# A change to a kernel

A Trainium2 kernel in raw Bass. Each change is traced through the code before it is run; then its result is given, and at the end why.

## The inputs

From the reference program:

~~~python
kernel_name = 'mk_flamingo_gated_d1_seqx_r4_30bc59'
~~~

The reference program's inputs, by name, type and shape:

~~~text
x: float32 [32, 112, 512]
ctx_2048: float32 [32, 375, 512]
mask_BxS2_bk0: bool [32, 375]
g_xattn: float32 [1]
g_ffn: float32 [1]
L0_ffn_Wg: float32 [512, 8]
L0_ffn_W: float32 [8, 512, 512]
L0_ffn_b: float32 [8, 512]
~~~

## The kernel

This version passes the check below. Parts that the changes do not touch are left out, as marked.

~~~python
from contextlib import ExitStack
import concourse.bass as bass
from concourse import mybir
F32 = mybir.dt.float32
F32R = mybir.dt.float32r
BF16 = mybir.dt.bfloat16
I32 = mybir.dt.int32
U32 = mybir.dt.uint32
U8 = mybir.dt.uint8
ALU = mybir.AluOpType
ACT = mybir.ActivationFunctionType
AX = mybir.AxisListType
P = 128
EPS = 1e-5
MASKED = -float(2**104)
TURN = 4
class Stage:
    def __init__(self, eng, name, shift):
        self.eng, self.reg = eng, eng.alloc_register(name)
        eng.reg_mov(self.reg, TURN + shift + 1)
    def number(self, j):
        return j.at + 1 if j.turn is None else self.eng.snap(self.reg)
    def begin(self, j):
        if j.turn is not None:
            self.eng.reg_add(self.reg, self.reg, 1)
class Count:
    def __init__(self, at, turn=None):
        self.at, self.turn = at, turn
    def plus(self, n):
        return Count(self.at + n, self.turn)
    def times(self, factor, more=0):
        if self.turn is None:
            return factor * self.at + more
        return self.turn * (factor * TURN) + (factor * self.at + more)
    def rounds(self, slots):
        if self.turn is None:
            return self.at // slots
        return self.turn * (TURN // slots) + self.at // slots
    def slot(self, slots):
        return self.at % slots
    def at_least(self, n):
        least = self.at if self.turn is None else TURN + self.at
        assert self.turn is None or least >= n
        return least >= n
    def within(self, n):
        return self.turn is not None or 0 <= self.at < n
def loop_end(last):
    return (last - 4) // TURN * TURN
def run(eng, first, last, body, loop_from=TURN):
    loop_to = loop_end(last)
    for n in range(first, loop_from):
        body(Count(n))
    with eng.Fori(loop_from // TURN, loop_to // TURN) as turn:
        for at in range(TURN):
            body(Count(at, turn))
    for n in range(loop_to, last):
        body(Count(n))
def build(nc, x, ctx, mask, g_attn, g_ffn, w_gate, w_exp, b_exp, out):
    B, S, D = x.shape
    M = ctx.shape[1]
    E = w_gate.shape[1]
    N = B * S
    KC = D // P
    MC = 3
    MP = M // MC
    ME = M + M % 2
    SCALE = 1.0 / float(D) ** 0.5
    REGION = 4096
    TILES = (N + E * (P - 1)) // P
    TAIL = loop_end(B + 2)
    SNAP = TAIL - 2
    EARLY = -(-(SNAP * S - E * (P - 1)) // P) // TURN * TURN
    NO_TOKEN = N
    LIST = E * REGION + P
    FILL = 64
# ... lines 76 to 78 left out
    mid = nc.dram_tensor("mid_rows", (N + 1, D), F32, kind="Internal").ap()
    mask_rows = nc.dram_tensor("mask_rows", (B, M), BF16, kind="Internal").ap()
    lst = nc.dram_tensor("token_list", (LIST, 4), F32, kind="Internal").ap()
    with ExitStack() as stack:
        def sb(name, shape, dt=F32):
            return stack.enter_context(nc.sbuf_tensor(name, shape, dt))
        def ps(name):
            return stack.enter_context(nc.psum_tensor(name, [P, 512], F32))
        def sem(name):
            return stack.enter_context(nc.semaphore(name))
        ident = sb("ident", [P, P])
        ones = sb("ones", [P, P])
        ones_bf = sb("ones_bf", [P, P], BF16)
        before = sb("before", [P, P], BF16)
# ... lines 93 to 98 left out
        upto = sb("upto", [1, E, E])
        tile_no = sb("tile_no", [1, TILES - EARLY, E])
        tile_row = sb("tile_row", [1, TILES - EARLY])
        unused = sb("unused", [P, FILL, 4])
        zeros = sb("zeros", [1, P])
        w_raw = sb("w_raw", [P, 2, D])
        w_hi = sb("w_hi", [P, E * KC * D], F32R)
        w_lo = sb("w_lo", [P, E * KC * D], F32R)
        wg_sb = sb("wg_sb", [P, KC, E])
        b_part = [sb(f"b_part{i}", [E * KC, P], BF16) for i in range(3)]
        b_rows = sb("b_rows", [3 * E, D], BF16)
        mask_u8 = sb("mask_u8", [B, M], U8)
        mask_add = sb("mask_add", [B, M], BF16)
        mask_row = sb("mask_row", [1, 4, M], BF16)
        any_valid = sb("any_valid", [B, 1])
        any_diag = sb("any_diag", [B, B])
        gate_in = sb("gate_in", [P, 2])
        gate_th = sb("gate_th", [P, 2])
        gv = sb("gv", [P, B])
        x_sb = sb("x_sb", [S, 4, D])
        ctx_sb = sb("ctx_sb", [P, 4, MC, D])
        xn = sb("xn", [S, D])
        xnT_hi = sb("xnT_hi", [P, KC, S], F32R)
        xnT_lo = sb("xnT_lo", [P, KC, S], F32R)
        ctxT_hi = sb("ctxT_hi", [P, KC, ME], F32R)
        ctxT_lo = sb("ctxT_lo", [P, KC, ME], F32R)
        pr = sb("pr", [S, M])
        prT = sb("prT", [MP, MC, S])
        x2 = sb("x2", [S, D])
        xn2 = sb("xn2", [S, D])
        b_raw, b_rest = xn2[0:E * KC, 0:P], [xn2[0:E * KC, (i + 1) * P:(i + 2) * P] for i in range(2)]
        xn2T = sb("xn2T", [P, KC, S])
        st1 = sb("st1", [S, 2, 6])
        mv1 = sb("mv1", [S, 2, 2])
        ve1 = sb("ve1", [S, 2, 2])
        ln1 = sb("ln1", [S, 2, 2])
        st2 = sb("st2", [S, 2, 6])
        mv2 = sb("mv2", [S, 2, 2])
        ve2 = sb("ve2", [S, 2, 1])
        nmax = sb("nmax", [S, 2])
# ... lines 139 to 141 left out
        rscale = sb("rscale", [S, 2])
        lmax = sb("lmax", [S, 1])
        lsh = sb("lsh", [S, 2, E])
        lexp = sb("lexp", [S, E])
# ... lines 146 to 155 left out
        pay = sb("pay", [S, 4, 4])
# ... lines 157 to 181 left out
        score_ps = [ps("score_ps0"), ps("score_ps1")]
        read_ps = ps("read_ps")
        prob_ps = ps("prob_ps")
        xT_ps = prob_ps
        x2T_ps = ps("x2T_ps")
        small_ps = ps("small_ps")
        lg_ps = small_ps[0:S, P:P + E]
        rank_ps = small_ps[0:S, P + E:P + 2 * E]
        valid_ps = small_ps[:, 256:256 + B]
        count_ps = prob_ps[0:1, KC * S:KC * S + E]
        row_ps = ctx_ps
        prT_last = ctx_sb[0:MP, 0, 2, 0:MC * S].rearrange("p (c s) -> p c s", c=MC)
        read_last_ps = score_ps[(B - 2) % 2]
        def weights_of(j):
            return prT_last if j.turn is None and j.at == B - 1 else prT
        def read_out_of(j):
            return read_last_ps if j.turn is None and j.at == B - 1 else read_ps
        y_ps = score_ps
        gate_ld, wg_ld, b_ld, mask_ld = sem("gate_ld"), sem("wg_ld"), sem("b_ld"), sem("mask_ld")
# ... lines 201 to 206 left out
        mid_st = [sem(f"mid_st{i}") for i in range(2)]
# ... lines 208 to 214 left out
        set_dve, any_ok, valid_mm, th_ok, gv_ok = (sem(n) for n in ("set_dve", "any_ok", "valid_mm", "th_ok", "gv_ok"))
        st1_ok, mv1_ok, ve1_ok, rs1_ok, nm1_ok, xn_ok = (
            sem(n) for n in ("st1_ok", "mv1_ok", "ve1_ok", "rs1_ok", "nm1_ok", "xn_ok"))
        xnT_mm, xnT_ok = sem("xnT_mm"), sem("xnT_ok")
        ctxT_mm = sem("ctxT_mm")
        ctxT_hi_ok, ctxT_ok = sem("ctxT_hi_ok"), sem("ctxT_ok")
        xnT_hi_ok = sem("xnT_hi_ok")
        score_mm, max_ok, nbias_ok, pr_ok = sem("score_mm"), sem("max_ok"), sem("nbias_ok"), sem("pr_ok")
        prT_mm, prT_ok, read_mm = sem("prT_mm"), sem("prT_ok"), sem("read_mm")
        rinv_ok, rscale_ok, x2_ok = sem("rinv_ok"), sem("rscale_ok"), sem("x2_ok")
        st2_ok, mv2_ok, ve2_ok, rs2_ok, xn2_ok, id_ok = (
            sem(n) for n in ("st2_ok", "mv2_ok", "ve2_ok", "rs2_ok", "xn2_ok", "id_ok"))
        xn2T_mm, xn2T_ok, lg_mm = sem("xn2T_mm"), sem("xn2T_ok"), sem("lg_mm")
        lmax_ok, lsh_ok, lsum_ok, key_ok, kmax_ok, hot_ok = (
            sem(n) for n in ("lmax_ok", "lsh_ok", "lsum_ok", "key_ok", "kmax_ok", "hot_ok"))
        linv_ok, scale_ok, rank_mm, acc_ok, posm_ok, posf_ok, pos_ok = (
            sem(n) for n in ("linv_ok", "scale_ok", "rank_mm", "acc_ok", "posm_ok", "posf_ok", "pos_ok"))
        count_mm, count_ok, early_map_step, late_map_step, early_map_ok, late_map_ok = (
            sem(n) for n in ("count_mm", "count_ok", "early_map_step", "late_map_step", "early_map_ok", "late_map_ok"))
        rnT_hi_ok = sem("rnT_hi_ok")
        take_ok, put_ok, rn_ok, rnT_mm, rnT_ok, y_mm, y_ok = (
            sem(n) for n in ("take_ok", "put_ok", "rn_ok", "rnT_mm", "rnT_ok", "y_mm", "y_ok"))
        CONSTS = 16
        block = stack.enter_context(nc.Block())
        def make_map(eng, step, ok, late, part):
# ... lines 240 to 258 left out
            else:
# ... lines 260 to 267 left out
                if not late:
                    step(eng.tensor_scalar(cum_cut[:, 1:E + 1], cum[:, :], float(EARLY), None, ALU.min))
                    eng.tensor_tensor(done[:, 0:E], cum_cut[:, 1:E + 1], cum_cut[:, 0:E], ALU.subtract).then_inc(ok, 1)
        @block.sync
        def _(sp):
            def load(j):
                sp.dma_start(x_sb[:, j.slot(4), :], x_rows[bass.ds(j.times(S), S), :]).then_inc(x_ld[j.slot(4)], 16)
                sp.dma_start(ctx_sb[0:MP, j.slot(4), :, :],
                             ctx[bass.ds(j.times(1), 1), :, :].rearrange("o (c p) d -> p (o c) d", c=MC)
                             ).then_inc(ctx_ld[j.slot(4)], 16)
            def load_mask(j):
                sp.dma_start(mask_row[:, j.slot(4), :], mask_rows[bass.ds(j.times(1), 1), :]
                             ).then_inc(mask_in[j.slot(4)], 16)
            def load_w(w):
                sp.dma_start(w_raw[:, w.slot(2), :], w_exp[bass.ds(w.times(P), P), :]).then_inc(w_ld[w.slot(2)], 16)
            sp.dma_start(mask_u8[:, :], mask).then_inc(mask_ld, 16)
            load(Count(0))
            sp.dma_start(gate_in[:, 0:1], g_attn.rearrange("(a b) -> a b", a=1).to_broadcast([P, 1])).then_inc(gate_ld, 16)
            sp.dma_start(gate_in[:, 1:2], g_ffn.rearrange("(a b) -> a b", a=1).to_broadcast([P, 1])).then_inc(gate_ld, 16)
            load(Count(1))
            sp.wait_ge(mask_ok, 2)
            sp.dma_start(mask_rows, mask_add[:, :]).then_inc(mask_mv, 16)
            sp.wait_ge(mask_mv, 16)
            for j in range(4):
                load_mask(Count(j))
            sp.dma_start(wg_sb[:, :, :], w_gate.rearrange("(k p) e -> p k e", p=P)).then_inc(wg_ld, 16)
            sp.dma_start(b_raw, b_exp.rearrange("e (c f) -> (e c) f", f=P)).then_inc(b_ld, 16)
            load_w(Count(0))
            load(Count(2))
# ... lines 297 to 304 left out
            sp.dma_start(mid[N:N + 1, :].rearrange("o (k p) -> o k p", p=P),
                         zeros[:, :].rearrange("o (k p) -> o k p", k=1).to_broadcast([1, KC, P])).then_inc(zero_st, 16)
            for i in range(3):
                sp.wait_ge(b_ok, (1, 3, 5)[i])
                sp.dma_start(b_rows[i * E:(i + 1) * E, :].rearrange("e (k p) -> e k p", p=P), b_part[i][:, :]
                             ).then_inc(b_mv, 16)
            def batch(i):
                if i.plus(2).within(B):
                    sp.wait_ge(w_lo_ok, i.times(1, 1))
                    load_w(i.plus(2))
                sp.wait_ge(x2_ok, i.times(1, 1))
                sp.dma_start(mid[bass.ds(i.times(S), S), :], x2[:, :]).then_inc(mid_st[i.slot(2)], 16)
                if i.plus(4).within(B):
                    load(i.plus(4))
                    load_mask(i.plus(4))
            run(sp, 0, B - 2, batch)
            def load_list(t):
                base = sp.value_load(tile_base[0:1, bass.ds(t.times(1), 1)], min_val=0, max_val=LIST - P)
                if t.at_least(4):
                    sp.wait_ge(take_ok, t.times(1, -3))
                sp.dma_start(li[:, bass.ds(t.times(1), 1), :].rearrange("p o c -> p (o c)"), lst[bass.ds(base, P), :]
                             ).then_inc(list_ld[t.slot(4)], 16)
# ... lines 327 to 335 left out
            for s in range(2):
                sp.wait_ge(mid_st[s], 16 * (B // 2))
            for s in range(4):
                sp.wait_ge(list_st[s], 16 * (B // 4))
# ... lines 340 to 344 left out
        def _(pool):
            pool.memset(ident[:, :], 0.0).then_inc(const, 1)
            pool.memset(ones_bf[:, :], 1.0).then_inc(const, 1)
            pool.memset(ones[:, :], 1.0).then_inc(const, 1)
            if ME > M:
                pool.memset(ctxT_hi[:, :, M:ME].bitcast(F32), 0.0).then_inc(pad_ok, 1)
# ... lines 351 to 360 left out
            def split(w):
                pool.tensor_tensor(w_lo[:, bass.ds(w.times(D), D)], w_raw[:, w.slot(2), :],
                                   w_hi[:, bass.ds(w.times(D), D)].bitcast(F32), ALU.subtract).then_inc(w_lo_ok, 1)
            def stats1(j):
                a = j.slot(2)
                if j.at_least(2):
                    pool.wait_ge(xn_ok, j.times(1, -1))
                pool.wait_ge(mv1_ok, j.times(1, 1))
                pool.tensor_tensor(ve1[:, a, 0:1], mv1[:, a, 1:2], eps[0:S, :], ALU.add).then_inc(ve1_ok, 1)
                pool.tensor_tensor(ve1[:, a, 1:2], mv1[:, a, 0:1], minus[0:S, :], ALU.mult).then_inc(ve1_ok, 1)
                pool.wait_ge(ve1_ok, j.times(2, 1))
                pool.tensor_tensor(ln1[:, a, 0:1], ve1[:, a, 0:1], half[0:S, :], ALU.pow).then_inc(rs1_ok, 1)
                pool.wait_ge(ve1_ok, j.times(2, 2))
                pool.wait_ge(rs1_ok, j.times(1, 1))
                pool.tensor_tensor(ln1[:, a, 1:2], ve1[:, a, 1:2], ln1[:, a, 0:1], ALU.mult).then_inc(nm1_ok, 1)
            def name(j):
                b = j.slot(4)
                if j.at_least(4):
                    pool.wait_ge(list_st[b], j.rounds(4) * 16)
                pool.tensor_copy(pay[:, b, 0:1], token_ids[0:S, bass.ds(j.times(1), 1)]).then_inc(id_ok, 1)
            def stats2(j):
                a, b = j.slot(2), j.slot(4)
                w = j.plus(1)
                pool.wait_ge(mv2_ok, j.times(1, 1))
                pool.tensor_tensor(ve2[:, a, :], mv2[:, a, 1:2], eps[0:S, :], ALU.add).then_inc(ve2_ok, 1)
                pool.tensor_copy(pay[:, b, 3:4], mv2[:, a, 0:1])
                if w.within(B):
                    pool.wait_ge(w_ld[w.slot(2)], w.rounds(2) * 16 + 16)
                    pool.wait_ge(w_hi_ok, w.times(1, 1))
                pool.wait_ge(ve2_ok, j.times(1, 1))
                pool.tensor_tensor(pay[:, b, 2:3], ve2[:, a, :], half[0:S, :], ALU.pow).then_inc(rs2_ok, 1)
                if w.within(B):
                    split(w)
            def file(j):
                now = filing.number(j)
                pool.wait_ge(pos_ok, now)
                pool.wait_ge(scale_ok, now)
                filing.begin(j)
                pool.indirect_dma_start(lst, bass.IndirectOffsetOnAxis(pos[:, j.slot(4):j.slot(4) + 1], 0),
                                        pay[:, j.slot(4), :], None).then_inc(list_st[j.slot(4)], 16)
            pool.iota(token_ids[:, :], [[S, B]], base=0, channel_multiplier=1).then_inc(const, 1)
            pool.memset(zeros[:, :], 0.0).then_inc(zero_ok, 1)
# ... lines 403 to 420 left out
            def late_constants():
                pool.memset(b_pick[:, :, :], 0.0).then_inc(pick_ok, 1)
                for i in range(3):
                    pool.wait_ge(pick_ok, i + 1)
                    pool.affine_select(out=b_pick[:, :, :], in_=b_pick[:, :, :], compare_op=ALU.not_equal, fill=1.0,
                                       base=-E * i, pattern=[[-1, E], [0, P]], channel_multiplier=1).then_inc(pick_ok, 1)
                pool.memset(unused[:, :, :], 0.0).then_inc(fill_ok, 1)
                pool.wait_ge(fill_ok, 1)
                pool.memset(unused[:, :, 0:1], float(NO_TOKEN)).then_inc(fill_ok, 1)
            def batch(i):
                at = i.at if i.turn is None else 0
                if i.plus(-1).within(B):
                    stats2(i.plus(-1))
                elif i.within(B):
                    pool.wait_ge(w_ld[i.slot(2)], 16)
                    pool.wait_ge(w_hi_ok, 1)
                    split(i)
                if at in (B - 1, B + 1):
                    tile(Count(-2 if at == B - 1 else 1))
                if i.plus(-2).within(B):
                    if i.plus(-2).at == 0 and i.turn is None:
                        pool.wait_ge(fill_st, 32)
                    file(i.plus(-2))
                if i.within(B):
                    name(i)
                if i.plus(3).within(B):
                    stats1(i.plus(3))
                if at == -3:
                    late_constants()
            def gather(t):
# ... lines 451 to 454 left out
                elif t.at == 0:
                    for s in range(2):
                        pool.wait_ge(mid_st[s], 16 * (SNAP // 2))
                if not t.at_least(4):
                    pool.wait_ge(read_mm, B - 3 + t.at)
# ... lines 460 to 462 left out
                pool.indirect_dma_start(rows[:, b, :], None, source,
                                        bass.IndirectOffsetOnAxis(take[:, b:b + 1], 0)).then_inc(row_ld[b], 16)
            def scatter(t):
                b = t.slot(4)
                now = scattering.number(t)
                pool.wait_ge(put_ok, now)
                pool.wait_ge(y_ok, now)
                scattering.begin(t)
                pool.indirect_dma_start(out, bass.IndirectOffsetOnAxis(put[:, b:b + 1], 0), res[:, b, :], None,
                                        bounds_check=N - 1, oob_is_err=False).then_inc(out_st[b], 16)
            def tile(i):
                if i.plus(4).within(TILES):
                    gather(i.plus(4))
                if i.within(TILES):
                    scatter(i)
            def batch_and_tiles(i):
                batch(i)
                at = i.at if i.turn is None else 0
                if at == B - 2:
                    tile(Count(-4))
                    tile(Count(-3))
                if at == B:
                    tile(Count(-1))
                    tile(Count(0))
            run(pool, -3, B + 2, batch_and_tiles)
            pool.wait_ge(zero_st, 16)
            for s in range(2):
                pool.wait_ge(mid_st[s], 16 * (B // 2))
            run(pool, 2, TILES, tile)
        @block.scalar
        def _(act):
            act.wait_ge(gate_ld, 32)
            act.activation(gate_th[:, :], gate_in[:, :], ACT.Tanh).then_inc(th_ok, 1)
            def ctx_part(j, k):
                act.wait_ge(ctxT_mm, j.times(4, k + 1))
                if k == 0 and j.at_least(1):
                    act.wait_ge(score_mm, j.times(1))
                act.activation(ctxT_hi[:, k, 0:M], ctx_ps[k % 2][:, 0:M], ACT.Copy).then_inc(ctxT_hi_ok, 1)
            def tile(t):
                act.wait_ge(rnT_mm, t.times(1, 1))
                if t.at_least(2):
                    act.wait_ge(y_mm, t.times(1, -1))
                act.activation(rnT_hi[:, t.slot(2), :], row_ps[t.slot(2)][:, :], ACT.Copy).then_inc(rnT_hi_ok, 1)
            def weights(j):
                a = j.slot(2)
                act.wait_ge(nbias_ok, j.times(1, 1))
                if j.at_least(1):
                    act.wait_ge(prT_mm, j.times(1))
                if j.at_least(2):
                    act.wait_ge(rinv_ok, j.times(1, -1))
                act.activation(pr[:, :], score_ps[a][0:S, 0:M], ACT.Exp, bias=nbias[:, a:a + 1], scale=SCALE,
                               accum_out=psum_row[:, a:a + 1]).then_inc(pr_ok, 1)
            def turned_weights(j):
                act.wait_ge(prT_mm, j.times(1, 1))
                if j.at_least(1) and weights_of(j) is prT:
                    act.wait_ge(read_mm, j.times(1))
                act.activation(weights_of(j)[:, :, :].rearrange("p c s -> p (c s)"), prob_ps[0:MP, 0:MC * S], ACT.Copy
                               ).then_inc(prT_ok, 1)
            def turned_x(j):
                act.wait_ge(xnT_mm, j.times(1, 1))
                if j.at_least(1):
                    act.wait_ge(score_mm, j.times(1))
                act.activation(xnT_hi[:, :, :].rearrange("p k s -> p (k s)"), xT_ps[:, 0:KC * S],
                               ACT.Copy).then_inc(xnT_hi_ok, 1)
            def apply1(j):
                a = j.slot(2)
                act.wait_ge(nm1_ok, j.times(1, 1))
                if j.at_least(1):
                    act.wait_ge(xnT_mm, j.times(1))
                act.activation(xn[:, :], x_sb[:, j.slot(4), :], ACT.Identity, bias=ln1[:, a, 1:2],
                               scale=ln1[:, a, 0:1]).then_inc(xn_ok, 1)
            def batch(i):
                at = i.at if i.turn is None else 0
                ahead, soon, gated = i.plus(1), i.plus(2), i.plus(-1)
                if at in (B, B + 1):
                    tile(Count(0 if at == B else 2))
                if at == B - 2:
                    turned_weights(i)
                if soon.within(B):
                    apply1(soon)
                j = i.plus(-2)
                if j.within(B):
                    act.wait_ge(lsh_ok, j.times(1, 1))
                    act.activation(lexp[:, :], lsh[:, j.slot(2), :], ACT.Exp,
                                   accum_out=lsum[:, j.slot(2):j.slot(2) + 1]).then_inc(lsum_ok, 1)
                if i.within(B) and at < B - 2:
                    turned_weights(i)
                if soon.within(B):
                    ctx_part(soon, 0)
                    ctx_part(soon, 1)
                if at == B - 2:
                    weights(ahead)
                if gated.within(B):
                    act.wait_ge(xn2T_mm, gated.times(1, 1))
                    if gated.at_least(1):
                        act.wait_ge(lg_mm, gated.times(1))
                    act.activation(xn2T[:, :, :].rearrange("p k s -> p (k s)"), x2T_ps[:, 0:KC * S], ACT.Copy
                                   ).then_inc(xn2T_ok, 1)
                if at == B:
                    tile(Count(1))
                if soon.within(B):
                    if at != -2:
                        turned_x(soon)
                    ctx_part(soon, 2)
                if ahead.within(B):
                    act.wait_ge(w_ld[ahead.slot(2)], ahead.rounds(2) * 16 + 16)
                if soon.within(B):
                    ctx_part(soon, 3)
                    if at == -2:
                        turned_x(soon)
                if ahead.within(B):
                    if at == B - 2:
                        turned_weights(ahead)
                    act.activation(w_hi[:, bass.ds(ahead.times(D), D)], w_raw[:, ahead.slot(2), :], ACT.Copy
                                   ).then_inc(w_hi_ok, 1)
                    if at != B - 2:
                        weights(ahead)
# ... lines 580 to 582 left out
        def _(dve):
            dve.wait_ge(mask_ld, 16)
            dve.tensor_scalar(mask_add[:, :], mask_u8[:, :], -1.0, -MASKED, ALU.add, ALU.mult).then_inc(mask_ok, 1)
            dve.tensor_reduce(any_valid[:, :], mask_u8[:, :], AX.X, ALU.max).then_inc(mask_ok, 1)
            aggregating1 = Stage(dve, "aggregating1", 3)
            aggregating2 = Stage(dve, "aggregating2", -1)
            def stats1(j):
                a = j.slot(2)
                dve.wait_ge(x_ld[j.slot(4)], j.rounds(4) * 16 + 16)
                dve.bn_stats(st1[:, a, :], x_sb[:, j.slot(4), :]).then_inc(st1_ok, 1)
            def aggregate1(j):
                a = j.slot(2)
                now = aggregating1.number(j)
                if j.at_least(2):
                    dve.wait_ge(nm1_ok, j.times(1, -1))
                dve.wait_ge(st1_ok, now)
                aggregating1.begin(j)
                dve.bn_aggr(mv1[:, a, :], st1[:, a, :]).then_inc(mv1_ok, 1)
            def which_valid():
                dve.wait_ge(mask_ok, 2)
                dve.wait_ge(const, 7)
                dve.tensor_scalar(any_diag[:, :], ident[0:B, 0:B], any_valid[:, :], None, ALU.mult).then_inc(any_ok, 1)
                dve.wait_ge(valid_mm, 1)
                dve.wait_ge(th_ok, 1)
                dve.tensor_scalar(gv[:, :], valid_ps, gate_th[:, 0:1], None, ALU.mult).then_inc(gv_ok, 1)
            def split_biases():
                dve.wait_ge(b_ld, 16)
                dve.tensor_copy(b_part[0][:, :], b_raw).then_inc(b_ok, 1)
                dve.wait_ge(b_ok, 1)
                dve.tensor_tensor(b_rest[0], b_raw, b_part[0][:, :], ALU.subtract).then_inc(b_ok, 1)
                dve.wait_ge(b_ok, 2)
                dve.tensor_copy(b_part[1][:, :], b_rest[0]).then_inc(b_ok, 1)
                dve.wait_ge(b_ok, 3)
                dve.tensor_tensor(b_rest[1], b_rest[0], b_part[1][:, :], ALU.subtract).then_inc(b_ok, 1)
                dve.wait_ge(b_ok, 4)
                dve.tensor_copy(b_part[2][:, :], b_rest[1]).then_inc(b_ok, 1)
                dve.wait_ge(gv_ok, 1)
                dve.wait_ge(const, 11)
                dve.wait_ge(acc_ok, 1)
            def residual(j):
                a = j.slot(2)
                if j.at_least(1):
                    before = j.plus(-1)
                    dve.wait_ge(mid_st[before.slot(2)], before.rounds(2) * 16 + 16)
                dve.wait_ge(rscale_ok, j.times(1, 1))
                dve.wait_ge(read_mm, j.times(1, 1))
                dve.scalar_tensor_tensor(x2[:, :], read_out_of(j)[0:S, :], rscale[:, a:a + 1], x_sb[:, j.slot(4), :],
                                         ALU.mult, ALU.add).then_inc(x2_ok, 1)
            def stats2(j):
                dve.wait_ge(x2_ok, j.times(1, 1))
                dve.bn_stats(st2[:, j.slot(2), :], x2[:, :]).then_inc(st2_ok, 1)
            def aggregate2(j):
                now = aggregating2.number(j)
                if j.at_least(2):
                    dve.wait_ge(rs2_ok, j.times(1, -1))
                dve.wait_ge(st2_ok, now)
                aggregating2.begin(j)
                dve.bn_aggr(mv2[:, j.slot(2), :], st2[:, j.slot(2), :]).then_inc(mv2_ok, 1)
            def choose(j, part):
                a = j.slot(2)
                if part == 0:
                    dve.wait_ge(lg_mm, j.times(1, 1))
                    dve.tensor_reduce(lmax[:, :], lg_ps, AX.X, ALU.max).then_inc(lmax_ok, 1)
                elif part == 1:
                    dve.wait_ge(lmax_ok, j.times(1, 1))
                    if j.at_least(2):
                        dve.wait_ge(lsum_ok, j.times(1, -1))
                    dve.tensor_scalar(lsh[:, a, :], lg_ps, lmax[:, :], None, ALU.subtract).then_inc(lsh_ok, 1)
                elif part == 2:
                    dve.wait_ge(lsh_ok, j.times(1, 1))
# ... lines 653 to 660 left out
            def place(j):
                a, b = j.slot(2), j.slot(4)
                dve.wait_ge(rank_mm, j.times(1, 1))
                dve.tensor_tensor(posm[:, :], rank_ps, hot[:, a, :], ALU.mult).then_inc(posm_ok, 1)
                dve.tensor_tensor(acc[0:S, :], acc[0:S, :], hot[:, a, :], ALU.add).then_inc(acc_ok, 1)
                dve.wait_ge(lsum_ok, j.times(1, 1))
                dve.reciprocal(linv[:, :], lsum[:, a:a + 1]).then_inc(linv_ok, 1)
                dve.wait_ge(posm_ok, j.times(1, 1))
                dve.tensor_reduce(pos_f[:, :], posm[:, :], AX.X, ALU.add).then_inc(posf_ok, 1)
                dve.wait_ge(id_ok, j.times(1, 1))
                dve.wait_ge(linv_ok, j.times(1, 1))
                dve.tensor_scalar(pay[:, b, 1:2], linv[:, :], gate_th[0:S, 1:2], None, ALU.mult
# ... lines 673 to 675 left out
            def take_rows(t):
                dve.wait_ge(list_ld[t.slot(4)], t.rounds(4) * 16 + 16)
                if t.at_least(4):
                    dve.wait_ge(row_ld[t.slot(4)], t.rounds(4) * 16)
                dve.tensor_copy(take[:, t.slot(4):t.slot(4) + 1],
                                li[:, bass.ds(t.times(1), 1), 0:1].rearrange("p o c -> p (o c)")).then_inc(take_ok, 1)
            def tile(i):
                t = i.plus(4)
                if t.within(TILES):
                    take_rows(t)
                t = i.plus(1)
                if t.within(TILES):
                    dve.wait_ge(rnT_mm, t.times(1, 1))
                    if t.at_least(2):
                        dve.wait_ge(y_mm, t.times(1, -1))
                    dve.wait_ge(rnT_hi_ok, t.times(1, 1))
                    dve.tensor_tensor(rnT_lo[:, t.slot(2), :], row_ps[t.slot(2)][:, :],
                                      rnT_hi[:, t.slot(2), :].bitcast(F32), ALU.subtract).then_inc(rnT_ok, 1)
                t = i.plus(2)
                if t.within(TILES):
                    dve.wait_ge(row_ld[t.slot(4)], t.rounds(4) * 16 + 16)
                    if t.at_least(2):
                        dve.wait_ge(rnT_mm, t.times(1, -1))
                    dve.tensor_scalar(rn[:, t.slot(2), :], rows[:, t.slot(4), :],
                                      li[:, bass.ds(t.times(1), 1), 3:4].rearrange("p o c -> p (o c)"),
                                      li[:, bass.ds(t.times(1), 1), 2:3].rearrange("p o c -> p (o c)"),
                                      ALU.subtract, ALU.mult).then_inc(rn_ok, 1)
                t = i
                if t.within(TILES):
                    b = t.slot(4)
                    if t.at_least(4):
                        dve.wait_ge(out_st[b], t.rounds(4) * 16)
                    dve.tensor_copy(put[:, b:b + 1], li[:, bass.ds(t.times(1), 1), 0:1].rearrange("p o c -> p (o c)")
                                    ).then_inc(put_ok, 1)
                    dve.wait_ge(y_mm, t.times(1, 1))
                    dve.scalar_tensor_tensor(res[:, b, :], y_ps[t.slot(2)][:, :],
                                             li[:, bass.ds(t.times(1), 1), 1:2].rearrange("p o c -> p (o c)"),
                                             rows[:, b, :], ALU.mult, ALU.add).then_inc(y_ok, 1)
            early_steps, late_steps = [0], [0]
            def early_step(ins):
                early_steps[0] += 1
                ins.then_inc(early_map_step, 1)
                dve.wait_ge(early_map_step, early_steps[0])
            def late_step(ins):
                late_steps[0] += 1
                ins.then_inc(late_map_step, 1)
                dve.wait_ge(late_map_step, late_steps[0])
            def read_counts(late):
                dve.wait_ge(count_mm, late + 1)
                dve.wait_ge(prT_ok, B if late else TAIL + 1)
                dve.tensor_scalar(cnt_i[:, :], count_ps, float(P - 1) if late else 0.0, None, ALU.add
                                  ).then_inc(count_ok, 1)
                dve.wait_ge(count_ok, 2 * late + 1)
                dve.tensor_scalar(til_i[:, :], cnt_i[:, :], 7, None, ALU.arith_shift_right).then_inc(count_ok, 1)
            def batch_and_tiles(i):
                at = i.at if i.turn is None else 0
                batch(i)
                if at == TAIL:
                    dve.wait_ge(count_ok, 2)
                    make_map(dve, early_step, early_map_ok, 0, 1)
                if at == TAIL + 1:
                    for part in range(2, 6):
                        make_map(dve, early_step, early_map_ok, 0, part)
                if at == B - 2:
                    tile(Count(-4))
                    tile(Count(-3))
                if at == B:
                    tile(Count(0))
            def apply2(j):
                dve.wait_ge(rs2_ok, j.times(1, 1))
                if j.at_least(1):
                    dve.wait_ge(xn2T_mm, j.times(1))
                dve.tensor_scalar(xn2[:, :], x2[:, :], mv2[:, j.slot(2), 0:1], pay[:, j.slot(4), 2:3],
                                  ALU.subtract, ALU.mult).then_inc(xn2_ok, 1)
            def low_part(j, k):
                dve.wait_ge(ctxT_hi_ok, j.times(4, k + 1))
                dve.tensor_tensor(ctxT_lo[:, k, 0:M], ctx_ps[k % 2][:, 0:M], ctxT_hi[:, k, 0:M].bitcast(F32), ALU.subtract
                                  ).then_inc(ctxT_ok, 1)
            def greatest(j):
                a = j.slot(2)
                dve.wait_ge(score_mm, j.times(1, 1))
                dve.tensor_reduce(nmax[:, a:a + 1], score_ps[a][0:S, 0:M], AX.X, ALU.max, negate=True
                                  ).then_inc(max_ok, 1)
            def exp_bias(j):
                a = j.slot(2)
                dve.wait_ge(max_ok, j.times(1, 1))
                if j.at_least(2):
                    dve.wait_ge(pr_ok, j.times(1, -1))
                dve.tensor_scalar(nbias[:, a:a + 1], nmax[:, a:a + 1], SCALE, None, ALU.mult).then_inc(nbias_ok, 1)
            def batch(i):
                at = i.at if i.turn is None else 0
# ... lines 767 to 788 left out
                    dve.tensor_tensor(rscale[:, a:a + 1], rinv[:, a:a + 1], gv[0:S, bass.ds(i.times(1), 1)], ALU.mult
                                      ).then_inc(rscale_ok, 1)
                if gated.within(B):
                    choose(gated, 3)
                    choose(gated, 4)
                if at == TAIL:
                    read_counts(0)
                if i.plus(1).within(B) and at != -1:
                    greatest(i.plus(1))
                if read.within(B):
                    apply2(read)
                if i.plus(1).within(B) and at != -1:
                    exp_bias(i.plus(1))
                if soon.within(B):
                    low_part(soon, 0)
                    low_part(soon, 1)
                if at == B + 1:
                    tile(Count(1))
                if at == B - 1:
                    dve.wait_ge(w_lo_ok, B - 1)
# ... lines 809 to 822 left out
                    exp_bias(Count(0))
                if soon.within(B) and at == -2:
                    turned_x(soon)
                if later.within(B):
                    aggregate1(later)
                if at == -3:
                    which_valid()
                if at == -1:
                    split_biases()
            def turned_x(j):
                dve.wait_ge(xnT_hi_ok, j.times(1, 1))
                dve.tensor_tensor(xnT_lo[:, :, :].rearrange("p k s -> p (k s)"), xT_ps[:, 0:KC * S],
                                  xnT_hi[:, :, :].rearrange("p k s -> p (k s)").bitcast(F32), ALU.subtract
                                  ).then_inc(xnT_ok, 1)
            run(dve, -3, B + 2, batch_and_tiles)
            for n in range(2, 2 * TURN):
                tile(Count(n))
                if n == 2:
                    read_counts(1)
                    dve.wait_ge(count_ok, 4)
                    dve.wait_ge(early_map_ok, 3)
                if n < 7:
# ... lines 845 to 847 left out
        def _(pe):
            def ctx_turn(j, k, gated=None):
                if k == 0:
                    pe.wait_ge(ctx_ld[j.slot(4)], j.rounds(4) * 16 + 16)
                if k >= 2 or j.at_least(1):
                    pe.wait_ge(ctxT_ok, j.times(4, k - 1))
                for c in range(MC):
                    last = pe.transpose(ctx_ps[k % 2][:, c * MP:(c + 1) * MP],
                                        ctx_sb[0:MP, j.slot(4), c, k * P:(k + 1) * P], ident[0:MP, 0:MP])
                    if c == MC - 1:
                        last.then_inc(ctxT_mm, 1)
                    if gated is not None:
                        gate(gated, c)
            def x_turn(j):
                pe.wait_ge(xn_ok, j.times(1, 1))
                for k in range(KC):
                    last = pe.transpose(xT_ps[:, k * S:(k + 1) * S], xn[:, k * P:(k + 1) * P],
                                        ident[0:S, 0:S])
                last.then_inc(xnT_mm, 1)
            def x2_turn(j):
                pe.wait_ge(xn2_ok, j.times(1, 1))
                for k in range(KC):
                    last = pe.transpose(x2T_ps[:, k * S:(k + 1) * S], xn2[:, k * P:(k + 1) * P],
                                        ident[0:S, 0:S])
                last.then_inc(xn2T_mm, 1)
            def gate(j, k):
                if k == 0:
                    pe.wait_ge(xn2T_ok, j.times(1, 1))
                    if j.at_least(1):
                        pe.wait_ge(posm_ok, j.times(1))
                last = pe.matmul(lg_ps, xn2T[:, k, :], wg_sb[:, k, :], start=(k == 0), stop=(k == KC - 1))
                if k == KC - 1:
                    last.then_inc(lg_mm, 1)
            def scores(j):
                a = j.slot(2)
                pe.wait_ge(xnT_ok, j.times(1, 1))
                pe.wait_ge(ctxT_ok, j.times(4, 4))
                for k in range(KC):
                    pe.matmul(score_ps[a][0:S, 0:ME], xnT_hi[:, k, :], ctxT_hi[:, k, :], start=(k == 0), stop=False)
                    pe.matmul(score_ps[a][0:S, 0:ME], xnT_lo[:, k, :], ctxT_hi[:, k, :], start=False, stop=False)
                    pe.matmul(score_ps[a][0:S, 0:ME], xnT_hi[:, k, :], ctxT_lo[:, k, :], start=False, stop=False)
                pe.wait_ge(mask_in[j.slot(4)], j.rounds(4) * 16 + 16)
                pe.matmul(score_ps[a][0:S, 0:M], ones_bf[0:1, 0:S], mask_row[0:1, j.slot(4), :],
                          start=False, stop=True).then_inc(score_mm, 1)
            def turn_weights(j):
                pe.wait_ge(pr_ok, j.times(1, 1))
                for c in range(MC):
                    last = pe.transpose(prob_ps[0:MP, c * S:(c + 1) * S], pr[:, c * MP:(c + 1) * MP],
                                        ident[0:S, 0:S])
                last.then_inc(prT_mm, 1)
            def ranks(j):
                a = j.slot(2)
                pe.wait_ge(hot_ok, j.times(1, 1))
                pe.wait_ge(acc_ok, j.times(1, 1))
                pe.matmul(rank_ps, ones_bf[:, 0:S], acc[:, :], start=True, stop=False)
                pe.matmul(rank_ps, before[0:S, 0:S], hot[:, a, :], start=False, stop=True).then_inc(rank_mm, 1)
            def read_out(j, c):
                a = j.slot(2)
                if c == 0:
                    pe.wait_ge(prT_ok, j.times(1, 1))
                    if j.at_least(1) and read_out_of(j) is read_ps:
                        pe.wait_ge(x2_ok, j.times(1))
                last = pe.matmul(read_out_of(j)[0:S, :], weights_of(j)[:, c, :], ctx_sb[0:MP, j.slot(4), c, :],
                                 start=(c == 0), stop=(c == MC - 1))
                if c == MC - 1:
                    last.then_inc(read_mm, 1)
            def expert_of(t):
                return pe.value_load(tile_expert[0:1, bass.ds(t.times(1), 1)], min_val=0, max_val=E - 1)
            def tile(i):
                expert = expert_of(i) if i.within(TILES) else None
                turn_rows(i.plus(1))
                products(i, expert)
            def turn_rows(t):
                if t.within(TILES):
                    a = t.slot(2)
                    pe.wait_ge(rn_ok, t.times(1, 1))
                    if t.at_least(2):
                        pe.wait_ge(rnT_ok, t.times(1, -1))
                    for k in range(KC):
                        last = pe.transpose(row_ps[a][:, k * P:(k + 1) * P], rn[:, a, k * P:(k + 1) * P], ident[:, :])
                    last.then_inc(rnT_mm, 1)
            def products(t, expert, then=None):
                if t.within(TILES):
# ... lines 931 to 934 left out
                    if t.turn is None and t.at < 2:
                        pe.wait_ge(x2_ok, B)
                    for k in range(KC):
                        chunk = bass.ds(expert * (KC * D) + k * D, D)
# ... lines 939 to 946 left out
            def count():
                pe.matmul(count_ps, ones_bf[0:S, 0:1], acc[0:S, :], start=True, stop=True).then_inc(count_mm, 1)
            def last_turns():
                ranks(Count(B - 2))
                x2_turn(Count(B - 1))
                turn_rows(Count(1))
            def batch(i):
                if i.turn is None and i.at == B:
                    pe.wait_ge(w_lo_ok, B)
                    pe.wait_ge(pick_ok, 4)
                    pe.wait_ge(b_mv, 48)
                    pe.wait_ge(early_map_ok, 2)
                    products(Count(0), expert_of(Count(0)), last_turns)
                if i.turn is None and i.at == B + 1:
                    tile(Count(1))
                at = i.at if i.turn is None else 0
                scored, now, turned, gated = i.plus(1), i, i.plus(2), i.plus(-1)
                if at == -1:
                    ctx_turn(turned, 0)
                    ctx_turn(turned, 1)
                if at == B - 2:
                    pe.wait_ge(xnT_ok, B)
                    turn_weights(now)
                if scored.within(B):
                    scores(scored)
                if at == TAIL:
                    pe.wait_ge(acc_ok, SNAP + 1)
                    count()
                if at == TAIL + 1:
                    pe.wait_ge(count_ok, 1)
                if now.within(B) and at < B - 2:
                    turn_weights(now)
                if turned.within(B) and at != -1:
                    ctx_turn(turned, 0)
                    ctx_turn(turned, 1)
                if at == B - 1:
                    for c in range(MC):
                        read_out(now, c)
                if at == B - 2:
                    read_out(now, 0)
                    read_out(now, 1)
                if i.plus(-2).within(B) and at != B:
                    ranks(i.plus(-2))
                if now.within(B) and at < B - 2:
                    read_out(now, 0)
                if gated.within(B) and at != B:
                    x2_turn(gated)
                if at == B - 1:
                    tile(Count(-1))
                if turned.within(B):
                    if at != -2:
                        x_turn(turned)
                    ctx_turn(turned, 2)
                    ctx_turn(turned, 3, gated if gated.within(B) else None)
                    if at == -2:
                        x_turn(turned)
                if at == B - 2:
                    read_out(now, 2)
                    turn_weights(scored)
                if gated.within(B):
                    for k in range(MC if turned.within(B) else 0, KC):
                        gate(gated, k)
                if now.within(B) and at < B - 2:
                    read_out(now, 1)
                if now.within(B) and at < B - 2:
                    read_out(now, 2)
            pe.wait_ge(const, 7)
            if ME > M:
                pe.wait_ge(pad_ok, 2)
            pe.wait_ge(any_ok, 1)
            pe.matmul(valid_ps, ones[0:B, :], any_diag[:, :], start=True, stop=True).then_inc(valid_mm, 1)
            for n in range(-2, 0):
                batch(Count(n))
            pe.wait_ge(const, CONSTS - 3)
            pe.wait_ge(wg_ld, 16)
            pe.wait_ge(gv_ok, 1)
            run(pe, 0, B + 2, batch)
            tile(Count(2))
            pe.wait_ge(acc_ok, B + 1)
            count()
            for t in range(3, 2 * TURN):
                tile(Count(t))
            pe.wait_ge(late_map_ok, 2)
            run(pe, 2 * TURN, TILES, tile, loop_from=2 * TURN)
_INS = ["x", "ctx_2048", "mask_BxS2_bk0", "g_xattn", "g_ffn", "L0_ffn_Wg", "L0_ffn_W", "L0_ffn_b"]
def kernel(**inputs):
# ... lines 1033 to 1038 left out
    for name in _INS:
# ... lines 1040 to 1043 left out
        args.append(nc.dram_tensor(f"in_{name}", a.shape, _mybir.dt.from_np(a.dtype), kind="ExternalInput").ap())
    b, s, d = inputs["x"].shape
    out = nc.dram_tensor("out_rows", (b * s, d), _mybir.dt.float32, kind="ExternalOutput").ap()
# ... lines 1047 to 1050 left out
~~~

## The check

Each version is built for the chip and then run in the instruction-level simulator with its race detector on. The run must end, and the outputs must be finite and agree with the reference within bounds. A version can fail by a data race, a semaphore race, a deadlock, NaN or inf, wrong values, a read of memory that it has not written, or a refusal by the build. The simulator fills memory that was never written with NaN and refuses most reads of bytes that still belong to an earlier tile.

## Change 1, to the kernel above

~~~diff
--- before.py
+++ after.py
@@ -105,6 +105,7 @@
         w_hi = sb("w_hi", [P, E * KC * D], F32R)
         w_lo = sb("w_lo", [P, E * KC * D], F32R)
         wg_sb = sb("wg_sb", [P, KC, E])
+        wg_mid = sb("wg_mid", [P, KC, E])
         b_part = [sb(f"b_part{i}", [E * KC, P], BF16) for i in range(3)]
         b_rows = sb("b_rows", [3 * E, D], BF16)
         mask_u8 = sb("mask_u8", [B, M], U8)
@@ -124,9 +125,8 @@
         ctxT_lo = sb("ctxT_lo", [P, KC, ME], F32R)
         pr = sb("pr", [S, M])
         prT = sb("prT", [MP, MC, S])
-        x2 = sb("x2", [S, D])
-        xn2 = sb("xn2", [S, D])
-        b_raw, b_rest = xn2[0:E * KC, 0:P], [xn2[0:E * KC, (i + 1) * P:(i + 2) * P] for i in range(2)]
+        x2 = sb("x2", [S, 2, D])
+        b_raw, b_rest = x2[0:E * KC, 1, 0:P], [x2[0:E * KC, 1, (i + 1) * P:(i + 2) * P] for i in range(2)]
         xn2T = sb("xn2T", [P, KC, S])
         st1 = sb("st1", [S, 2, 6])
         mv1 = sb("mv1", [S, 2, 2])
@@ -188,6 +188,7 @@
         lg_ps = small_ps[0:S, P:P + E]
         rank_ps = small_ps[0:S, P + E:P + 2 * E]
         valid_ps = small_ps[:, 256:256 + B]
+        wg_sum_ps = small_ps[:, 320:320 + E]
         count_ps = prob_ps[0:1, KC * S:KC * S + E]
         row_ps = ctx_ps
         prT_last = ctx_sb[0:MP, 0, 2, 0:MC * S].rearrange("p (c s) -> p c s", c=MC)
@@ -222,8 +223,9 @@
         score_mm, max_ok, nbias_ok, pr_ok = sem("score_mm"), sem("max_ok"), sem("nbias_ok"), sem("pr_ok")
         prT_mm, prT_ok, read_mm = sem("prT_mm"), sem("prT_ok"), sem("read_mm")
         rinv_ok, rscale_ok, x2_ok = sem("rinv_ok"), sem("rscale_ok"), sem("x2_ok")
-        st2_ok, mv2_ok, ve2_ok, rs2_ok, xn2_ok, id_ok = (
-            sem(n) for n in ("st2_ok", "mv2_ok", "ve2_ok", "rs2_ok", "xn2_ok", "id_ok"))
+        st2_ok, mv2_ok, ve2_ok, rs2_ok, id_ok = (
+            sem(n) for n in ("st2_ok", "mv2_ok", "ve2_ok", "rs2_ok", "id_ok"))
+        wg_mm, wg_ok = sem("wg_mm"), sem("wg_ok")
         xn2T_mm, xn2T_ok, lg_mm = sem("xn2T_mm"), sem("xn2T_ok"), sem("lg_mm")
         lmax_ok, lsh_ok, lsum_ok, key_ok, kmax_ok, hot_ok = (
             sem(n) for n in ("lmax_ok", "lsh_ok", "lsum_ok", "key_ok", "kmax_ok", "hot_ok"))
@@ -313,7 +315,7 @@
                     sp.wait_ge(w_lo_ok, i.times(1, 1))
                     load_w(i.plus(2))
                 sp.wait_ge(x2_ok, i.times(1, 1))
-                sp.dma_start(mid[bass.ds(i.times(S), S), :], x2[:, :]).then_inc(mid_st[i.slot(2)], 16)
+                sp.dma_start(mid[bass.ds(i.times(S), S), :], x2[:, i.slot(2), :]).then_inc(mid_st[i.slot(2)], 16)
                 if i.plus(4).within(B):
                     load(i.plus(4))
                     load_mask(i.plus(4))
@@ -543,7 +545,8 @@
                 j = i.plus(-2)
                 if j.within(B):
                     act.wait_ge(lsh_ok, j.times(1, 1))
-                    act.activation(lexp[:, :], lsh[:, j.slot(2), :], ACT.Exp,
+                    act.wait_ge(rs2_ok, j.times(1, 1))
+                    act.activation(lexp[:, :], lsh[:, j.slot(2), :], ACT.Exp, scale=pay[:, j.slot(4), 2:3],
                                    accum_out=lsum[:, j.slot(2):j.slot(2) + 1]).then_inc(lsum_ok, 1)
                 if i.within(B) and at < B - 2:
                     turned_weights(i)
@@ -605,6 +608,11 @@
                 dve.wait_ge(valid_mm, 1)
                 dve.wait_ge(th_ok, 1)
                 dve.tensor_scalar(gv[:, :], valid_ps, gate_th[:, 0:1], None, ALU.mult).then_inc(gv_ok, 1)
+            def center_router():
+                dve.wait_ge(wg_mm, 1)
+                dve.wait_ge(wg_ld, 16)
+                dve.scalar_tensor_tensor(wg_mid[:, :, :], wg_sum_ps.rearrange("p (o e) -> p o e", o=1).to_broadcast([P, KC, E]),
+                                         -1.0 / D, wg_sb[:, :, :], ALU.mult, ALU.add).then_inc(wg_ok, 1)
             def split_biases():
                 dve.wait_ge(b_ld, 16)
                 dve.tensor_copy(b_part[0][:, :], b_raw).then_inc(b_ok, 1)
@@ -621,16 +629,16 @@
                 dve.wait_ge(acc_ok, 1)
             def residual(j):
                 a = j.slot(2)
-                if j.at_least(1):
-                    before = j.plus(-1)
-                    dve.wait_ge(mid_st[before.slot(2)], before.rounds(2) * 16 + 16)
+                if j.at_least(2):
+                    dve.wait_ge(mid_st[a], j.rounds(2) * 16)
+                    dve.wait_ge(xn2T_mm, j.times(1, -1))
                 dve.wait_ge(rscale_ok, j.times(1, 1))
                 dve.wait_ge(read_mm, j.times(1, 1))
-                dve.scalar_tensor_tensor(x2[:, :], read_out_of(j)[0:S, :], rscale[:, a:a + 1], x_sb[:, j.slot(4), :],
+                dve.scalar_tensor_tensor(x2[:, a, :], read_out_of(j)[0:S, :], rscale[:, a:a + 1], x_sb[:, j.slot(4), :],
                                          ALU.mult, ALU.add).then_inc(x2_ok, 1)
             def stats2(j):
                 dve.wait_ge(x2_ok, j.times(1, 1))
-                dve.bn_stats(st2[:, j.slot(2), :], x2[:, :]).then_inc(st2_ok, 1)
+                dve.bn_stats(st2[:, j.slot(2), :], x2[:, j.slot(2), :]).then_inc(st2_ok, 1)
             def aggregate2(j):
                 now = aggregating2.number(j)
                 if j.at_least(2):
@@ -741,12 +749,6 @@
                     tile(Count(-3))
                 if at == B:
                     tile(Count(0))
-            def apply2(j):
-                dve.wait_ge(rs2_ok, j.times(1, 1))
-                if j.at_least(1):
-                    dve.wait_ge(xn2T_mm, j.times(1))
-                dve.tensor_scalar(xn2[:, :], x2[:, :], mv2[:, j.slot(2), 0:1], pay[:, j.slot(4), 2:3],
-                                  ALU.subtract, ALU.mult).then_inc(xn2_ok, 1)
             def low_part(j, k):
                 dve.wait_ge(ctxT_hi_ok, j.times(4, k + 1))
                 dve.tensor_tensor(ctxT_lo[:, k, 0:M], ctx_ps[k % 2][:, 0:M], ctxT_hi[:, k, 0:M].bitcast(F32), ALU.subtract
@@ -795,8 +797,6 @@
                     read_counts(0)
                 if i.plus(1).within(B) and at != -1:
                     greatest(i.plus(1))
-                if read.within(B):
-                    apply2(read)
                 if i.plus(1).within(B) and at != -1:
                     exp_bias(i.plus(1))
                 if soon.within(B):
@@ -829,6 +829,7 @@
                     which_valid()
                 if at == -1:
                     split_biases()
+                    center_router()
             def turned_x(j):
                 dve.wait_ge(xnT_hi_ok, j.times(1, 1))
                 dve.tensor_tensor(xnT_lo[:, :, :].rearrange("p k s -> p (k s)"), xT_ps[:, 0:KC * S],
@@ -865,9 +866,9 @@
                                         ident[0:S, 0:S])
                 last.then_inc(xnT_mm, 1)
             def x2_turn(j):
-                pe.wait_ge(xn2_ok, j.times(1, 1))
+                pe.wait_ge(x2_ok, j.times(1, 1))
                 for k in range(KC):
-                    last = pe.transpose(x2T_ps[:, k * S:(k + 1) * S], xn2[:, k * P:(k + 1) * P],
+                    last = pe.transpose(x2T_ps[:, k * S:(k + 1) * S], x2[:, j.slot(2), k * P:(k + 1) * P],
                                         ident[0:S, 0:S])
                 last.then_inc(xn2T_mm, 1)
             def gate(j, k):
@@ -875,7 +876,7 @@
                     pe.wait_ge(xn2T_ok, j.times(1, 1))
                     if j.at_least(1):
                         pe.wait_ge(posm_ok, j.times(1))
-                last = pe.matmul(lg_ps, xn2T[:, k, :], wg_sb[:, k, :], start=(k == 0), stop=(k == KC - 1))
+                last = pe.matmul(lg_ps, xn2T[:, k, :], wg_mid[:, k, :], start=(k == 0), stop=(k == KC - 1))
                 if k == KC - 1:
                     last.then_inc(lg_mm, 1)
             def scores(j):
@@ -972,8 +973,6 @@
                 if at == TAIL:
                     pe.wait_ge(acc_ok, SNAP + 1)
                     count()
-                if at == TAIL + 1:
-                    pe.wait_ge(count_ok, 1)
                 if now.within(B) and at < B - 2:
                     turn_weights(now)
                 if turned.within(B) and at != -1:
@@ -993,6 +992,8 @@
                     x2_turn(gated)
                 if at == B - 1:
                     tile(Count(-1))
+                if at == TAIL:
+                    pe.wait_ge(count_ok, 1)
                 if turned.within(B):
                     if at != -2:
                         x_turn(turned)
@@ -1018,8 +1019,12 @@
             for n in range(-2, 0):
                 batch(Count(n))
             pe.wait_ge(const, CONSTS - 3)
+            pe.wait_ge(gv_ok, 1)
             pe.wait_ge(wg_ld, 16)
-            pe.wait_ge(gv_ok, 1)
+            for k in range(KC):
+                last = pe.matmul(wg_sum_ps, ones[:, :], wg_sb[:, k, :], start=(k == 0), stop=(k == KC - 1))
+            last.then_inc(wg_mm, 1)
+            pe.wait_ge(wg_ok, 1)
             run(pe, 0, B + 2, batch)
             tile(Count(2))
             pe.wait_ge(acc_ok, B + 1)
~~~

### Trace

1. The hunks in order.
- `wg_mid` [P, KC, E] is added in SBUF.
- `x2` becomes [S, 2, D] and `xn2` goes. `b_raw` and `b_rest` move to slot 1 of `x2`.
- `wg_sum_ps` is `small_ps` columns 320 to 320+E.
- Semaphore `xn2_ok` goes; `wg_mm` and `wg_ok` come.
- The store to `mid` reads `x2[:, i.slot(2), :]`.
- The router Exp on the scalar engine gains a wait on `rs2_ok` and `scale=pay[:, j.slot(4), 2:3]`.
- `center_router` is added on the vector engine and called after `split_biases` at -1.
- `residual` gets new waits and a slot, and `stats2` gets the slot.
- `apply2` and its call go.
- `x2_turn` waits `x2_ok` and transposes `x2`; `gate` uses `wg_mid`.
- The `count_ok` wait on the tensor engine moves from TAIL+1 to TAIL, before `x_turn`.
- The tensor prologue adds KC column-sum matmuls and a wait on `wg_ok`.

2. Is the algebra the same? `ones` transposed times `wg_sb[:, k, :]`, accumulated over k, puts the column sum of Wg on every partition. `center_router` forms wg - sum/D. Then x2 @ wg_mid = x2 @ Wg - mean·colsum, which is (x2 - mean) @ Wg. The factor rstd is positive, so the maximum stays at the same expert, and Exp receives rstd·(l - lmax) through the per-partition scale. The sum in `lsum` equals the old one. Parts of `choose` are left out; the printed `lsh` still has its maximum at 0. The values agree.

3. Are the new operands legal? `center_router` has one PSUM tensor input with a step-0 middle dim, an immediate, and one SBUF input; the Trainium skill's PSUM page allows at most one PSUM tensor input on VectorE, so this form passes. Exp takes an [S,1] fp32 pointer scale, as `apply1` already does. `ones` and `wg_sb` are both F32 with an output of E columns inside one bank. SBUF growth is 16·E bytes per partition, because the second `x2` slot replaces `xn2`.

4. Does `wg_sum_ps` collide in `small_ps`? The bank also holds `valid_ps`, `lg_ps` and `rank_ps`. The tensor engine executes `pe.wait_ge(gv_ok, 1)` first, so the vector read of `valid_ps` is finished. Its next access to that bank comes in `run(pe, 0, ...)`, after `pe.wait_ge(wg_ok, 1)`, which follows the vector read. The `start=(k == 0)` clears bits for the whole bank, but no other group is open then. Even if B filled columns 256 to 320, the sums start at 320, after the last read. Closed by the `wg_ok` wait, which also covers the first read of `wg_mid`.

5. Can the prologue hang? The vector engine stops in `center_router` at -1 until `wg_mm`. The tensor engine must first finish batches -2 and -1. Batch -1 needs `ctxT_ok` 3 and 4, `xnT_ok` 1, then 5 and 6 for `ctx_turn(1, 2)` and `ctx_turn(1, 3)`. The `ctxT_ok` counts come from `low_part(0, *)` and from `low_part(1, 0)` and `low_part(1, 1)`, in the vector batch before `split_biases`, and `xnT_ok` 1 comes from `turned_x(0)`. `x_turn(1)` needs `xn_ok` 2 from the scalar engine, whose input statistics come from earlier items. `wg_ld` is loaded by sync without any dependence on these. No cycle.

6. Are the biases safe in slot 1? The load completes under `b_ld` 16. All readers and writers of `b_raw` and `b_rest` are vector instructions in batch -1. The first other writer of slot 1 is `residual(1)`, later on the same in-order queue; between them stands `center_router` with its waits on the tensor engine. E*KC partitions fitted `xn2[S, D]` and the new view has the same S. Before `residual(1)` the vector engine waits in `exp_bias(1)` for `max_ok` 2, the increment of `greatest(1)`, a vector instruction after those reads, and only a write after a read is at stake.

7. Are the `x2` slots reused too early? For j=2, slot 0: `mid_st[0]` must reach 16 (store 0) and `xn2T_mm` 1 (`x2_turn(0)`). For j=5, slot 1: `j.rounds(2)*16` is 32, which is stores 1 and 3, and `xn2T_mm` 4 covers `x2_turn(3)`. For j=B-1 with B even: 16·(B/2-1) covers store B-3, and `xn2T_mm` B-2 covers `x2_turn(B-3)`. Store j+2 on one semaphore is issued only after `x2_ok` j+3, which follows the completed store j, so no partial counts mix. With j.at = -1 in the loop, rounds gives 2·turn - 1, the same number, and the assertion in `at_least(2)` sees 3. `bn_stats` reads on the same engine as the writer, behind `x2_ok`, and `aggregate2(j)` waits for its `st2_ok` before `residual(j+2)`. Closed.

8. Which orders went with `apply2`? First, its `rs2_ok` wait ordered `pay` column 2 ahead of `file`. The new chain is Exp waiting `rs2_ok` j+1, then `lsum_ok`, then `place` with `dve.wait_ge(lsum_ok, j.times(1, 1))`, then `scale_ok`, then `file`. Restored. Second, `mv2` reuse is guarded by `aggregate2` itself, which waits `rs2_ok` j-1.

9. Who overwrites `pay` column 2 while Exp reads it? `stats2(j+4)` on the pool comes after `name(j+4)`, which waits `list_st[b]`, hence `file(j)`, hence `scale_ok`, hence `lsum_ok` j+1. The read is over. Does Exp's wait hang? For j=i-2 it needs pool `stats2(i-2)` in pool batch i-1, which needs `w_hi_ok` i, produced in scalar batch i-2. No cycle.

10. What else did `xn2_ok` order? The old `x2_turn` held the tensor engine behind vector work preceding `apply2`, including `read_counts(0)`. That read of `count_ps` is in `prob_ps`, the bank `x_turn` writes. Does `x_turn(TAIL+2)` now race it? The moved `pe.wait_ge(count_ok, 1)` stands at TAIL before `x_turn`, and `count_ok` 1 is the increment of that very PSUM read. Between `count()` and the wait, only `turn_weights(TAIL)` writes the bank, and `read_counts` waits `prT_ok` TAIL+1, which follows it. Closed.

11. Can that moved wait hang? `read_counts(0)` needs `prT_ok` TAIL+1, from `turned_weights(TAIL)`, whose transposes precede the wait. The scalar work before it needs `xnT_mm` from batch TAIL-1 and router items of TAIL-2, whose `gate` ran in tensor batch TAIL-1. Some vector lines of `batch` are left out, so their order is not judged.

12. Other banks: `x2T_ps` is rewritten by `x2_turn(j)` after `gate(j-1)` waited `xn2T_ok` j. `xT_ps` after `turn_weights` is held by `read_out(now, 0)` waiting `prT_ok`. `score_ps` is held by `turn_weights(i-1)` waiting `pr_ok`. In `small_ps`, `ranks` waits `hot_ok`, after the `lg_ps` reads, and `gate` waits `posm_ok`. None leaned on `xn2_ok`.

13. Weighing: no fault was found. The riskiest access is `x_turn(TAIL+2)` in the bank of the count read, closed by the moved `count_ok` wait; the next is slot reuse of `x2`, closed by the `mid_st` and `xn2T_mm` waits. What remains is the unprinted part of the vector `batch` and of `choose`. The forecast is a pass.

Verdict before the run: it passes the check (chance of passing: 87 in 100).

### Result

The version passed the check. It also gave the right result on a Trainium2 chip.

## Why change 1 passed

A near version failed with a data race:

~~~text
PsumBankConflict: PSUM bank conflict (core 0): PE WRITE(prob_ps) and the earlier DVE READ(prob_ps) both use PSUM bank 5, partitions 0-31, and nothing orders them: the earlier instruction is DVE instruction #714 and engine PE is only synchronized with DVE instructions through #713.
Prior Instruction I-2478 : DVE TensorScalarPtr wait:S[prT_ok]>=29 out=[dt.int32@cnt_i_set:[[8, 1], [1, 8]]] in=[dt.float32@prob_ps_set+448:[[512, 1], [1, 8]], 0] op0=AluOpType.add reverse0=False op1=AluOpType.bypass reverse1=False apply_transpose=False is_tensor_scalar_addr=False is_scalar_tensor_tensor=False is_tensor_tensor_scan=False negate_second_output=False  update:S[count_ok]++1
[cut]
~~~

From that version to this one:

~~~diff
--- before.py
+++ after.py
@@ -974,6 +974,4 @@
                     pe.wait_ge(acc_ok, SNAP + 1)
                     count()
-                if at == TAIL + 1:
-                    pe.wait_ge(count_ok, 1)
                 if now.within(B) and at < B - 2:
                     turn_weights(now)
@@ -995,4 +993,6 @@
                 if at == B - 1:
                     tile(Count(-1))
+                if at == TAIL:
+                    pe.wait_ge(count_ok, 1)
                 if turned.within(B):
                     if at != -2:
~~~

The change deletes `apply2` and with it the `xn2_ok` wait in `x2_turn`. In the tensor batch at TAIL that wait likely kept the engine, before `x_turn`, behind the vector engine's `read_counts(0)`; the definition of `read` is left out.

`count_ps` and `xT_ps` both lie in `prob_ps`. The counts start at column 448, after the columns `x_turn` writes, but the message's conflict goes by bank and partitions ("PSUM bank 5, partitions 0-31"). The skill page's rule is likewise bank and quadrant.

The message's `prT_ok` wait of 29 is TAIL + 1, so TAIL is 28, and its read is the first instruction of `read_counts(0)`, which increments `count_ok`. In the near version `pe.wait_ge(count_ok, 1)` stands at TAIL + 1, after `x_turn(turned)` of TAIL. The message finds PE synchronized only through DVE #713, one short of the read, #714.

It does not name the PE instruction. By the printed tensor `batch` it is a transpose of `x_turn(TAIL + 2)`: `turn_weights(TAIL)` is ordered before the read by `prT_ok`, and `x_turn` is the next writer of the bank. With the wait at TAIL, ahead of `x_turn`, the order holds.

The trace in hindsight. The deciding step was 10: it named the lost order, the shared bank and the moved `count_ok` wait, and the near run confirms that hazard. Its account of the old order rests on the left-out definition of `read`.

Step 6 is false in "All readers and writers of `b_raw` and `b_rest` are vector instructions": the sync queue's DMA writes `b_raw`, behind `b_ld` 16. Its "only a write after a read is at stake" also misses that `residual(1)` overwrites written bytes; those writes are covered by `b_ld` 16 and by `b_ok` waits 2 and 4.

Step 5 rests on left-out lines for `low_part(0, 2)` and `low_part(0, 3)`, which `ctxT_ok` 3 and 4 need: only the calls with k 0 and 1 are printed. Step 7 takes j.at = -1 for `residual` from left-out lines; step 8's `scale_ok` increment is left out too. The pass settles step 11's doubt about a hang for this run.

To carry over. When a removed instruction takes a semaphore wait with it, list every earlier access on the signalling engine that the wait also ordered, including reads of other columns in a PSUM bank that the waiting engine writes next, and check that a remaining wait stands before that write.
